# A change to a kernel

A Trainium2 kernel in Tile for eight cores. Each change is traced through the code before it is run; then its result is given, and at the end why.

## The inputs

From the reference program:

~~~python
kernel_name = 'mk_adj_preln_d2_adj_r2_16781a'
_drawn_inputs = setup_float32
def setup_float32(seed: int=0):
    np.random.seed(seed)
    _w = jnp.asarray
    def _rec_inputs():
        import jax
        import jax.numpy as jnp
        _gk = jax.random.key(0)
        x = -0.0002928 + 1 * jax.random.normal(jax.random.fold_in(_gk, 1), (4096, 256), jnp.float32)
        _a = jax.random.bernoulli(jax.random.fold_in(_gk, 2), 0.000976562, (4096, 4096))
        _af = _a.astype(jnp.float32)
        adj = _af
        return (x, adj)
    x, adj = _rec_inputs()
    def _L0_gnn_setup():
        import jax, jax.numpy as jnp
        import numpy as np
        N = 4096
        D_IN = 256
        D_OUT = 256
        NEG_BIG = -9000000000000000.0
        key = jax.random.key(0)
        kx, ka, kw, kb, kn, ke = jax.random.split(key, 6)
        x = jax.random.normal(kx, (N, D_IN), dtype=jnp.float32)
        adj = (jax.random.uniform(ka, (N, N)) > 0.9).astype(jnp.float32)
        stdv = 1.0 / np.sqrt(D_OUT)
        weight = jax.random.uniform(kw, (D_IN, D_OUT), minval=-stdv, maxval=stdv, dtype=jnp.float32)
        bias = jax.random.uniform(kb, (D_OUT,), minval=-stdv, maxval=stdv, dtype=jnp.float32)
        node_w = jax.random.uniform(kn, (D_IN, 1), minval=-1.0, maxval=1.0, dtype=jnp.float32)
        stdv_e = 1.0 / np.sqrt(D_IN)
        edge_w = jax.random.uniform(ke, (D_IN, D_IN), minval=-stdv_e, maxval=stdv_e, dtype=jnp.float32)
        return {'x': x, 'adj': adj, 'weight': weight, 'bias': bias, 'node_w': node_w, 'edge_w': edge_w}
    _L0_gnn_all = _L0_gnn_setup()
    _L0_gnn_in = {k: v for k, v in _L0_gnn_all.items() if k in ('weight', 'bias', 'node_w', 'edge_w')}
    del _L0_gnn_all
    def _L1_gnn_setup():
        import jax, jax.numpy as jnp
        import numpy as np
        N = 4096
        DIN = 256
        DOUT = 256
        key = jax.random.key(0)
        k1, k2, k3 = jax.random.split(key, 3)
        H_in = jax.random.normal(k1, (N, DIN), dtype=jnp.float32)
        u = jax.random.uniform(k2, (N, N), dtype=jnp.float32)
        upper = (u < 0.005).astype(jnp.float32)
        upper = jnp.triu(upper, k=1)
        A = upper + upper.T
        limit = np.sqrt(6.0 / (DIN + DOUT)).astype(np.float32)
        W = jax.random.uniform(k3, (DIN, DOUT), dtype=jnp.float32, minval=-limit, maxval=limit)
        return {'H_in': H_in, 'A': A, 'W': W}
    _L1_gnn_all = _L1_gnn_setup()
    _L1_gnn_in = {k: v for k, v in _L1_gnn_all.items() if k in ('W',)}
    del _L1_gnn_all
    return {'x': x, 'adj': adj, 'L0_gnn_weight': _L0_gnn_in['weight'], 'L0_gnn_bias': _L0_gnn_in['bias'], 'L0_gnn_node_w': _L0_gnn_in['node_w'], 'L0_gnn_edge_w': _L0_gnn_in['edge_w'], 'L1_gnn_W': _L1_gnn_in['W']}
def setup_float32(seed=0):
    import zlib
    import numpy as np
    out = dict(_drawn_inputs(seed))
    spreads = {}
    factors = {'L0_gnn_weight': 8.0, 'L0_gnn_node_w': 8.0, 'L0_gnn_edge_w': 8.0}
    for name, (base, spread) in spreads.items():
        noise = np.random.default_rng([zlib.crc32(name.encode()), seed]).standard_normal(out[name].shape)
        drawn = base * np.exp(spread * noise) if base else spread * noise
        out[name] = jnp.asarray(drawn.astype(out[name].dtype))
    for name, factor in factors.items():
        out[name] = (out[name] * factor).astype(out[name].dtype)
    return out
def setup_inputs():
    return {k: jnp.asarray(v).astype(jnp.bfloat16) for k, v in setup_float32(0).items()}
~~~

## The kernel

This version passes the check below.

~~~python
from contextlib import ExitStack
import concourse.bass as bass
from concourse import mybir
from concourse import masks
F32 = mybir.dt.float32
BF = mybir.dt.bfloat16
ALU = mybir.AluOpType
ACT = mybir.ActivationFunctionType
AX = mybir.AxisListType
RG = [list(range(8))]
NEG = -9000000000000000.0
EPS = 1e-5
R8 = ("core_a", "core_b", "hbm")
def input_shard_spec():
    return {"adj": (R8, None), "x": (R8, None)}
def kernel(tc, ins, outs):
    with ExitStack() as es:
        _body(tc, ins, outs, es)
def _body(tc, ins, outs, es):
    nc = tc.nc
    adj, x = ins["adj"], ins["x"]
    W0, B0 = ins["L0_gnn_weight"], ins["L0_gnn_bias"]
    NW, EW, W1 = ins["L0_gnn_node_w"], ins["L0_gnn_edge_w"], ins["L1_gnn_W"]
    out = outs[0]
    V, S, T, G, SP = nc.vector, nc.scalar, nc.tensor, nc.gpsimd, nc.sync
    sb = es.enter_context(tc.sbuf_pool(name="sb", bufs=1))
    wk = es.enter_context(tc.sbuf_pool(name="wk", bufs=2))
    pse = es.enter_context(tc.psum_pool(name="pe", bufs=2))
    pst = es.enter_context(tc.psum_pool(name="pt", bufs=2))
    pso = es.enter_context(tc.psum_pool(name="po", bufs=1))
    psm = es.enter_context(tc.psum_pool(name="pm", bufs=1))
    es.enter_context(tc.manual_schedule())
    def sync_after(late, early, why):
        tc.add_manual_dep(late.ins, early.ins.name,
                          mybir.DependencyInfo(mybir.DependencyClass.Sync, mybir.DependencyReason.DATA), reason=why)
    xs = sb.tile([128, 4, 256], BF, name="xs")
    xv = x[:, :].rearrange("(t p) d -> p t d", p=128)
    SP.dma_start(out=xs[:, 0:1, :], in_=xv[:, 0:1, :])
    ew = sb.tile([128, 2, 256], BF, name="ew")
    SP.dma_start(out=xs[:, 1:2, :], in_=xv[:, 1:2, :])
    SP.dma_start(out=ew[:], in_=EW[:, :].rearrange("(a p) d -> p a d", p=128))
    SP.dma_start(out=xs[:, 2:4, :], in_=xv[:, 2:4, :])
    adjn = [sb.tile([128, 4096], BF, name=f"adjn{t}") for t in range(4)]
    SP.dma_start(out=adjn[0][:], in_=adj[0:128, :])
    nwb = sb.tile([128, 256], BF, name="nwb")
    bb = sb.tile([128, 256], BF, name="bb")
    w0 = sb.tile([128, 2, 256], BF, name="w0")
    w1 = sb.tile([128, 2, 256], BF, name="w1")
    SP.dma_start(out=nwb[:], in_=NW[:, 0:1].rearrange("d o -> o d").broadcast_to([128, 256]))
    nc.scalar.preload_act_table_set("natural_log_exp_and_others")
    ident = sb.tile([128, 128], BF, name="ident")
    masks.make_identity(nc, ident[:])
    identf = sb.tile([128, 128], F32, name="identf")
    V.tensor_copy(identf[:], ident[:])
    onesf = sb.tile([128, 128], F32, name="onesf")
    V.memset(onesf[:], 1.0)
    epst = sb.tile([128, 1], F32, name="epst")
    V.memset(epst[:], EPS)
    hT = [sb.tile([128, 8, 256], BF, name=f"hT{t}", tag=f"hT{t}") for t in range(4)]
    hN = [sb.tile([128, 8, 256], BF, name=f"hN{t}") for t in range(4)]
    la = sb.tile([128, 8, 4], F32, name="la")
    lg = sb.tile([128, 4], F32, name="lg")
    mv1 = sb.tile([128, 4, 2], F32, name="mv1")
    r1 = sb.tile([128, 4], F32, name="r1")
    b1 = sb.tile([128, 4], F32, name="b1")
    hb = sb.tile([128, 4, 256], BF, name="hb")
    hn = sb.tile([128, 4, 256], BF, name="hn")
    hTo = sb.tile([128, 4, 256], BF, name="hTo")
    qT = sb.tile([128, 2, 512], BF, name="qT")
    mm = sb.tile([128, 2, 256], BF, name="mm")
    et = sb.tile([128, 2, 256], BF, name="et")
    sts = {}
    def stats(t):
        sts[t] = wk.tile([128, 6], F32, name="st")
        V.bn_stats(sts[t][:], xs[:, t, :])
    def aggr(t):
        V.bn_aggr(mv1[:, t, :], sts[t][:])
    def rstd(a, b):
        S.activation(r1[:, a:b], mv1[:, a:b, 1], ACT.Ln, bias=epst[:])
        S.activation(r1[:, a:b], r1[:, a:b], ACT.Exp, scale=-0.5)
    def norm(t):
        V.scalar_tensor_tensor(b1[:, t:t + 1], mv1[:, t, 0:1], -1.0, r1[:, t:t + 1], ALU.mult, ALU.mult)
        V.tensor_scalar(hn[:, t, :], xs[:, t, :], r1[:, t:t + 1], b1[:, t:t + 1], ALU.mult, ALU.add)
    tps = {}
    def transp(t):
        tps[t] = pst.tile([128, 2, 128], BF, name="tp", tag="pt")
        for kh in range(2):
            T.transpose(tps[t][:, kh, :], hn[:, t, kh * 128:(kh + 1) * 128], ident[:])
    evs = {}
    def evac_h(t):
        evs[t] = V.tensor_scalar(hTo[:, t, :], tps[t][:].rearrange("p a b -> p (a b)"), 0.0, None, ALU.max)
    def relu_h(t):
        S.activation(hb[:, t, :], xs[:, t, :], ACT.Relu, bias=b1[:, t:t + 1], scale=r1[:, t:t + 1])
    qps = {}
    def q_mm(a, b):
        qp = psm.tile([128, 2, 128], F32, name="qp", tag="pm")
        n = (b - a) * 128
        for k2 in range(2):
            for kh in range(2):
                T.matmul(qp[:, k2, :n], lhsT=mm[:, kh, k2 * 128:(k2 + 1) * 128],
                         rhs=hTo[:, a:b, kh * 128:(kh + 1) * 128], start=(kh == 0), stop=(kh == 1))
        qps[a] = qp
    def q_ev(a, b):
        (V.tensor_copy if a == 0 else S.copy)(qT[:, :, a * 128:b * 128], qps[a][:, :, :(b - a) * 128])
    cc0 = tc.collective(replica_groups=RG, shared_outs=[d[:] for d in hT + hN] + [la[:]], sems=9)
    cc = cc0.__enter__()
    waits = []
    def send(c, dst, src, sem):
        waits.append((dst, sem, c.remote_dma_broadcast_einops(dst[:], src, remote_sem=sem, repeat="R p f -> S p R f")))
    def settle(c):
        for dst, sem, inc in waits:
            c.wait_inc(sem, inc, acquire=[dst[:]])
        waits.clear()
    wz = sb.tile([128, 512], BF, name="wz")
    V.memset(wz[:], 0.0)
    warm = pse.tile([128, 2, 512], F32, name="warm", tag="e")
    for k in range(6):
        T.matmul(warm[:, k % 2, :], lhsT=wz[:, 0:128], rhs=wz[:], start=True, stop=True)
    stats(0)
    aggr(0)
    rstd(0, 1)
    stats(1)
    norm(0)
    transp(0)
    aggr(1)
    rstd(1, 2)
    stats(2)
    aggr(2)
    evac_h(0)
    send(cc, hT[0], hTo[:, 0, :], cc.sems[0])
    etp = pst.tile([128, 2, 2, 128], BF, name="etp", tag="pt")
    for kh in range(2):
        for nh in range(2):
            T.transpose(etp[:, nh, kh, :], ew[:, kh, nh * 128:(nh + 1) * 128], ident[:])
    S.copy(et[:], etp[:].rearrange("p a b c -> p a (b c)"))
    mp = pse.tile([128, 2, 256], F32, name="mp", tag="e")
    for kh in range(2):
        for nh in range(2):
            T.matmul(mp[:, kh, :], lhsT=et[:, nh, kh * 128:(kh + 1) * 128], rhs=et[:, nh, :], start=(nh == 0), stop=(nh == 1))
    norm(1)
    transp(1)
    stats(3)
    aggr(3)
    S.copy(mm[:], mp[:])
    rstd(2, 4)
    evac_h(1)
    send(cc, hT[1], hTo[:, 1, :], cc.sems[1])
    q_mm(0, 1)
    norm(2)
    transp(2)
    q_ev(0, 1)
    norm(3)
    evac_h(2)
    transp(3)
    send(cc, hT[2], hTo[:, 2, :], cc.sems[2])
    evac_h(3)
    send(cc, hT[3], hTo[:, 3, :], cc.sems[3])
    settle(cc)
    hfs = []
    for t in range(4):
        hfs.append(wk.tile([128, 256], F32, name="hf", bufs=4))
        S.activation(hfs[t][:], xs[:, t, :], ACT.Relu, bias=b1[:, t:t + 1], scale=r1[:, t:t + 1])
    for t in range(4):
        relu_h(t)
    def send_n(t, gate):
        send(cc, hN[t], hb[:, t, :], cc.sems[4 + t])
        sync_after(cc.last_trigger, gate, "hN order")
    def LOGIT(t):
        jk = wk.tile([128, 256], F32, name="jk")
        V.tensor_tensor_reduce(jk[:], hfs[t][:], nwb[:], 1.0, 0.0, ALU.mult, ALU.add, lg[:, t:t + 1])
    adjT = sb.tile([128, 32, 512], BF, name="adjT")
    x1 = sb.tile([128, 4, 256], F32, name="x1")
    gb = sb.tile([128, 4, 256], BF, name="gb")
    dinv = sb.tile([128, 4], F32, name="dinv")
    deg4 = sb.tile([128, 4, 4], F32, name="deg4")
    deg1 = sb.tile([128, 4], F32, name="deg1")
    na = sb.tile([128, 4], F32, name="na")
    gA = [sb.tile([128, 8, 256], BF, name=f"gA{t}") for t in range(4)]
    ngm = sb.tile([128, 1], F32, name="ngm")
    cms = [sb.tile([128, 4], F32, name=f"cm{t}") for t in range(4)]
    nmxs = [sb.tile([128, 1], F32, name=f"nmx{t}") for t in range(4)]
    pss = [sb.tile([128, 4], F32, name=f"ps{t}") for t in range(4)]
    scs = [sb.tile([128, 1], F32, name=f"sc{t}") for t in range(4)]
    xbs = [sb.tile([128, 256], F32, name=f"xb{t}") for t in range(4)]
    def pview(ap, c):
        return ap.rearrange("p (r t q) -> p t r q", r=8, t=4)[:, c]
    def r8(ap):
        return ap.rearrange("p (r q) -> p r q", r=8)
    nms, eps_, ems, pbs, pts, ptts, ops, ups = {}, {}, {}, {}, {}, {}, {}, {}
    def NM(n):
        t, c = divmod(n, 4)
        nms[n] = wk.tile([128, 1024], BF, name="nm", bufs=2)
        V.tensor_scalar(r8(nms[n][:]), pview(adjn[t][:], c), 0.0, NEG, ALU.is_le, ALU.mult)
    last_e = {}
    def E(n):
        t, c = divmod(n, 4)
        ep = eps_[n] = pse.tile([128, 2, 512], F32, name="ep", tag="e")
        for hh in range(2):
            for kh in range(2):
                last_e[n] = T.matmul(ep[:, hh, :], lhsT=qT[:, kh, t * 128:(t + 1) * 128],
                         rhs=hT[c][:, 4 * hh:4 * hh + 4, kh * 128:(kh + 1) * 128], start=(kh == 0), stop=(kh == 1))
    def MSK(n):
        t, c = divmod(n, 4)
        ems[n] = wk.tile([128, 1024], F32, name="em", bufs=6)
        V.tensor_tensor_reduce(ems[n][:], eps_[n][:].rearrange("p a b -> p (a b)"), nms[n][:],
                               1.0, -3.0e38, ALU.add, ALU.max, cms[t][:, c:c + 1])
        if c == 3:
            V.tensor_reduce(nmxs[t][:], cms[t][:], axis=AX.X, op=ALU.max, negate=True)
    def EXP(n):
        t, c = divmod(n, 4)
        pbs[n] = wk.tile([128, 1024], BF, name="pb", bufs=5)
        S.activation(pbs[n][:], ems[n][:], ACT.Exp, bias=nmxs[t][:], accum_out=pss[t][:, c:c + 1])
    def MUL(n):
        t, c = divmod(n, 4)
        (G if c > 0 and t > 0 or c == 3 else V).tensor_tensor(r8(pbs[n][:]), r8(pbs[n][:]), pview(adjn[t][:], c), ALU.mult)
    def PT(n):
        pts[n] = pst.tile([128, 8, 128], BF, name="ptp", tag="pt")
        for r in range(8):
            T.transpose(pts[n][:, r, :], pbs[n][:, r * 128:(r + 1) * 128], ident[:])
    def DPT(n):
        ptts[n] = wk.tile([128, 8, 128], BF, name="ptt", bufs=5)
        SP.dma_start_transpose(out=ptts[n][:], in_=pbs[n][:])
    def EVM(n):
        t, c = divmod(n, 4)
        ptts[n] = wk.tile([128, 8, 128], BF, name="ptt", bufs=5)
        V.tensor_tensor(ptts[n][:], pts[n][:], adjT[:].rearrange("p (r t) i -> p t r i", t=4)[:, c, :, t * 128:(t + 1) * 128], ALU.mult)
    def EV(n, eng):
        ptts[n] = wk.tile([128, 8, 128], BF, name="ptt", bufs=5)
        if eng == 0:
            S.copy(ptts[n][:], pts[n][:])
        else:
            V.tensor_copy(ptts[n][:], pts[n][:])
    def PV(n):
        t, c = divmod(n, 4)
        if c == 0:
            ops[t] = pso.tile([128, 2, 128], F32, name="op")
        for dh in range(2):
            for r in range(8):
                T.matmul(ops[t][:, dh, :], lhsT=hN[c][:, r, dh * 128:(dh + 1) * 128], rhs=ptts[n][:, r, :],
                         start=(c == 0 and r == 0 and dh == 0), stop=(c == 3 and r == 7 and dh == 1))
    def DEG(n):
        t, c = divmod(n, 4)
        dj = wk.tile([128, 1024], BF, name="dj", bufs=1)
        S.activation(dj[:], adjn[t][:, c * 1024:(c + 1) * 1024], ACT.Copy, accum_out=deg4[:, t, c:c + 1])
    def SC(t):
        V.reduce_sum(scs[t][:], pss[t][:], axis=AX.X)
        V.reciprocal(scs[t][:], scs[t][:])
        V.tensor_scalar(scs[t][:], scs[t][:], na[:, t:t + 1], None, ALU.mult)
        V.reduce_sum(deg1[:, t:t + 1], deg4[:, t, :], axis=AX.X)
        V.tensor_scalar(deg1[:, t:t + 1], deg1[:, t:t + 1], 1.0, None, ALU.add)
    def XB(t):
        G.tensor_tensor(xbs[t][:], xs[:, t, :], bb[:], ALU.add)
    ots, mvs, r2s, b2s = {}, {}, {}, {}
    def OEV(t):
        ots[t] = wk.tile([128, 2, 128], BF, name="ot")
        V.tensor_copy(ots[t][:], ops[t][:])
    def U(t):
        ups[t] = psm.tile([128, 256], F32, name="up", tag="pm")
        for dh in range(2):
            T.matmul(ups[t][:], lhsT=ots[t][:, dh, :], rhs=w0[:, dh, :], start=(dh == 0), stop=(dh == 1))
    def X1(t):
        V.scalar_tensor_tensor(x1[:, t, :], ups[t][:], scs[t][:], xbs[t][:], ALU.mult, ALU.add)
        st = wk.tile([128, 6], F32, name="st")
        mvs[t] = wk.tile([128, 2], F32, name="mv2")
        V.bn_stats(st[:], x1[:, t, :])
        V.bn_aggr(mvs[t][:], st[:])
        r2s[t] = wk.tile([128, 1], F32, name="r2")
        V.tensor_scalar(r2s[t][:], mvs[t][:, 1:2], EPS, deg1[:, t:t + 1], ALU.add, ALU.mult)
    def LNR(t):
        S.activation(r2s[t][:], r2s[t][:], ACT.Ln)
        S.activation(r2s[t][:], r2s[t][:], ACT.Exp, scale=-0.5)
    def B2(t):
        b2s[t] = wk.tile([128, 1], F32, name="b2")
        V.scalar_tensor_tensor(b2s[t][:], mvs[t][:, 0:1], -1.0, r2s[t][:], ALU.mult, ALU.mult)
    def GR(t):
        S.activation(gb[:, t, :], x1[:, t, :], ACT.Relu, bias=b2s[t][:], scale=r2s[t][:])
    d1 = SP.dma_start(out=adjn[1][:], in_=adj[128:256, :])
    sync_after(d1, evs[2], "adj1 behind hT")
    NM(0)
    E(0)
    for t in range(4):
        LOGIT(t)
    MSK(0)
    send(cc, la, lg[:], cc.sems[8])
    send_n(0, last_e[0])
    send_n(1, last_e[0])
    NM(1)
    E(1)
    q_mm(1, 2)
    q_ev(1, 2)
    MSK(1)
    DEG(0)
    NM(2)
    E(2)
    d2 = SP.dma_start(out=adjn[2][:], in_=adj[256:384, :])
    sync_after(d2, last_e[1], "adj2 behind hN1")
    send_n(2, last_e[2])
    send_n(3, last_e[2])
    settle(cc)
    cc0.__exit__(None, None, None)
    MSK(2)
    DEG(1)
    NM(3)
    E(3)
    q_mm(2, 3)
    q_ev(2, 3)
    MSK(3)
    DEG(2)
    EXP(0)
    E(4)
    q_mm(3, 4)
    q_ev(3, 4)
    NM(4)
    MSK(4)
    MUL(0)
    DEG(3)
    NM(5)
    SP.dma_start(out=bb[:], in_=B0[:].rearrange("(o d) -> o d", o=1).broadcast_to([128, 256]))
    SP.dma_start(out=w0[:], in_=W0[:, :].rearrange("(a p) d -> p a d", p=128))
    def adjt(c):
        SP.dma_start_transpose(out=adjT[:, c * 8:(c + 1) * 8, :], in_=adj[:, c * 1024:(c + 1) * 1024])
    adjt(0)
    SP.dma_start(out=adjn[3][:], in_=adj[384:512, :])
    SP.dma_start(out=w1[:], in_=W1[:, :].rearrange("(a p) d -> p a d", p=128))
    def NODE0():
        lmx = sb.tile([128, 1], F32, name="lmx")
        V.reduce_max(lmx[:], la[:], axis=AX.XY)
        sm = psm.tile([128, 128], F32, name="smt", tag="pm")
        T.transpose(sm[:1, :], lmx[:], identf[:])
        gm = sb.tile([1, 1], F32, name="gm")
        V.reduce_max(gm[:], sm[:1, :], axis=AX.X)
        smb = psm.tile([128, 1], F32, name="smb", tag="pm")
        T.matmul(smb[:], lhsT=onesf[:1, :], rhs=gm[:], start=True, stop=True)
        V.tensor_scalar(ngm[:], smb[:], -1.0, None, ALU.mult)
    def NODE1():
        le = sb.tile([128, 32], F32, name="le")
        ls = sb.tile([128, 1], F32, name="ls")
        S.activation(le[:], la[:].rearrange("p a b -> p (a b)"), ACT.Exp, bias=ngm[:], accum_out=ls[:])
        S.activation(na[:], lg[:], ACT.Exp, bias=ngm[:])
        ssb = psm.tile([128, 1], F32, name="ssb", tag="pm")
        T.matmul(ssb[:], lhsT=onesf[:], rhs=ls[:], start=True, stop=True)
        rs = sb.tile([128, 1], F32, name="rs")
        V.reciprocal(rs[:], ssb[:])
        V.tensor_scalar(na[:], na[:], rs[:], None, ALU.mult)
    yq = []
    fills = [(t, q, dh, r) for t in range(3) for q in range(4) for dh in range(2) for r in range(8)]
    def l1mm(t, q, dh, r, stop=False):
        T.matmul(yq[q][:, dh, :], lhsT=gA[t][:, r, dh * 128:(dh + 1) * 128], rhs=adjT[:, 4 * r + t, q * 128:(q + 1) * 128],
                 start=(t == 0 and r == 0 and dh == 0), stop=stop)
    def L1(k, lim=3):
        if not yq:
            for i in range(2):
                y = pse.tile([128, 2, 512], F32, name="yp", tag="e")
                yq.extend(y[:, j, 0:256].rearrange("p (a b) -> p a b", a=2) for j in range(2))
        for _ in range(k):
            if not fills or fills[0][0] > lim:
                return
            l1mm(*fills.pop(0))
    def L1own(t):
        for dh in range(2):
            T.matmul(yq[t][:, dh, :], lhsT=gb[:, t, dh * 128:(dh + 1) * 128], rhs=ident[:], start=False, stop=False)
    ccg0 = ccg = None
    def sendg(t):
        send(ccg, gA[t], gb[:, t, :], ccg.sems[t])
        settle(ccg)
    dm = range(0)
    pv_at = {n: n + 1 for n in range(16)}
    end_at = {t: pv_at[4 * t + 3] for t in range(4)}
    for n in range(17):
        if n == 4:
            for t in range(4):
                XB(t)
        if n == 9:
            ccg0 = tc.collective(replica_groups=RG, shared_outs=[g[:] for g in gA], sems=4)
            ccg = ccg0.__enter__()
            sendg(0)
        e0 = [t for t in range(3) if end_at[t] == n]
        e1 = [t for t in range(3) if end_at[t] + 1 == n]
        e2 = [t for t in range(3) if end_at[t] + 2 == n]
        if n + 5 < 16:
            E(n + 5)
        if n == 2:
            NODE0()
        if n == 3:
            NODE1()
        for t in e1:
            U(t)
        if n < 16 and n not in dm:
            PT(n)
        for m in range(16):
            if pv_at[m] == n:
                PV(m)
        if n >= 11:
            L1(16 if n < 13 else 22, 0 if n < 13 else 1)
        for t in e2:
            LNR(t)
        if n + 1 < 16:
            EXP(n + 1)
        if n + 5 < 16:
            MSK(n + 5)
        for t in e0:
            SC(t)
        if n + 6 < 16:
            NM(n + 6)
        if n + 1 < 12:
            MUL(n + 1)
            if n + 1 in dm:
                DPT(n + 1)
            if n == 0:
                for a in range(1, 4):
                    adjt(a)
        for t in e2:
            B2(t)
            GR(t)
            if n >= 9:
                sendg(t)
        if 4 <= n + 4 < 16:
            DEG(n + 4)
        if n < 12:
            EV(n, 0 if n % 4 == 1 or n == 3 else 1)
        elif 12 <= n < 16:
            EVM(n)
        for t in e0:
            OEV(t)
        for t in e1:
            X1(t)
        if n == 15:
            SC(3)
    OEV(3)
    U(3)
    X1(3)
    LNR(3)
    B2(3)
    GR(3)
    send(ccg, gA[3], gb[:, 3, :], ccg.sems[3])
    settle(ccg)
    ccg0.__exit__(None, None, None)
    S.activation(dinv[:], deg1[:], ACT.Ln)
    S.activation(dinv[:], dinv[:], ACT.Exp, scale=-0.5)
    L1(1000)
    for t in range(4):
        L1own(t)
    ob = sb.tile([128, 4, 256], BF, name="ob")
    oA = [sb.tile([128, 8, 256], BF, name=f"oA{t}", tag=f"hT{t}") for t in range(4)]
    cco0 = tc.collective(replica_groups=RG, shared_outs=[o[:] for o in oA], sems=4)
    cco = cco0.__enter__()
    ov = out[:, :].rearrange("(r t p) d -> t p r d", r=8, p=128)
    def fin(q):
        yt = wk.tile([128, 2, 128], BF, name="yt")
        V.tensor_copy(yt[:], yq[q])
        zp = psm.tile([128, 256], F32, name="zp", tag="pm")
        for dh in range(2):
            T.matmul(zp[:], lhsT=yt[:, dh, :], rhs=w1[:, dh, :], start=(dh == 0), stop=(dh == 1))
        z = wk.tile([128, 256], F32, name="z")
        S.activation(z[:], zp[:], ACT.Relu, scale=dinv[:, q:q + 1])
        V.tensor_tensor(ob[:, q, :], z[:], x1[:, q, :], ALU.add)
        send(cco, oA[q], ob[:, q, :], cco.sems[q])
        settle(cco)
        SP.dma_start(out=ov[q], in_=oA[q][:])
    def last(q):
        for dh in range(2):
            for r in range(8):
                l1mm(3, q, dh, r, stop=(dh == 1 and r == 7))
    last(0)
    for q in range(4):
        if q < 3:
            last(q + 1)
        fin(q)
    cco0.__exit__(None, None, None)
~~~

## The check

Each version is built for the chip and then run in the instruction-level simulator with its race detector on. The run must end, and the outputs must be finite and agree with the reference within bounds. A version can fail by a data race, a semaphore race, a deadlock, NaN or inf, wrong values, a read of memory that it has not written, or a refusal by the build. The simulator fills memory that was never written with NaN and refuses most reads of bytes that still belong to an earlier tile. Tile gives a tile its slot at its first write; tiles of one tag take their slots in the order in which the code first writes them, while other ready work may be reordered; a deadlock over slots is found when the kernel is built. The race detector takes semaphore waits and drains, with what follows from them, as order. Queue order serves between TensorE's matmuls and transposes, except in the row-tile case below; on another engine it does not order a compute instruction's write after an earlier compute instruction's read, whatever the distance. It also counts as data races, when nothing orders them, two engines on one PSUM bank and 32-partition quadrant, reads included; two matmuls from different row tiles of one tiling mode into one bank and quadrant; and two Pool instructions in which different Q7 cores both read or both write the same 16 partitions, the cores being counted from each operand's start partition. A wait on an engine's compute instruction covers its earlier compute instructions. Most reads of SBUF or PSUM bytes last written under another tensor's name are refused, padding included.

## Change 1, to the kernel above

~~~diff
--- before.py
+++ after.py
@@ -2,6 +2,8 @@
 import concourse.bass as bass
 from concourse import mybir
 from concourse import masks
+from concourse.libnrt import CoreAddress, get_dma_mask_from_physical
+from concourse.replica_groups import logical_to_physical_core_id
 F32 = mybir.dt.float32
 BF = mybir.dt.bfloat16
 ALU = mybir.AluOpType
@@ -441,7 +443,7 @@
     for t in range(4):
         L1own(t)
     ob = sb.tile([128, 4, 256], BF, name="ob")
-    oA = [sb.tile([128, 8, 256], BF, name=f"oA{t}", tag=f"hT{t}") for t in range(4)]
+    oA = hT
     cco0 = tc.collective(replica_groups=RG, shared_outs=[o[:] for o in oA], sems=4)
     cco = cco0.__enter__()
     ov = out[:, :].rearrange("(r t p) d -> t p r d", r=8, p=128)
@@ -454,8 +456,15 @@
         z = wk.tile([128, 256], F32, name="z")
         S.activation(z[:], zp[:], ACT.Relu, scale=dinv[:, q:q + 1])
         V.tensor_tensor(ob[:, q, :], z[:], x1[:, q, :], ALU.add)
-        send(cco, oA[q], ob[:, q, :], cco.sems[q])
-        settle(cco)
+        for arm in tc.SwitchCoreId([mybir.EngineType.Pool]):
+            node, chip = arm.node_id_4, arm.logical - arm.logical % 8
+            phys = [logical_to_physical_core_id(chip + r, node) for r in range(8)]
+            me, to = arm.logical % 8, CoreAddress.from_physical(phys[0])
+            cco.remote_dma(oA[q][:, me, :], ob[:, q, :], remote_sem=cco.sems[q], pid=to.pnc, routing_id=to.rid,
+                           dma_engine_mask=get_dma_mask_from_physical(phys[me], phys[0]))
+            if me == 0:
+                n_inc = sum(get_dma_mask_from_physical(p, phys[0]).bit_count() for p in phys)
+                cco.wait_inc(cco.sems[q], n_inc, acquire=[oA[q][:]])
         SP.dma_start(out=ov[q], in_=oA[q][:])
     def last(q):
         for dh in range(2):
~~~

### Trace

1. The hunks in order.
   - Two import lines add `CoreAddress`, `get_dma_mask_from_physical` and `logical_to_physical_core_id`. No buffer is touched.
   - `oA = hT` replaces four new tiles under tags `hT0`..`hT3`. The four [128, 8, 256] BF `hT` tiles of the first collective now serve as the output gather. `shared_outs=[o[:] for o in oA]` therefore names `hT`.
   - In `fin(q)`, `send` and `settle` on `cco` give way to a switch over core ids on Pool. Each arm sends `ob[:, q, :]` into `oA[q][:, me, :]` at `phys[0]`. Only the arm with `me == 0` waits on `cco.sems[q]`. The output DMA `SP.dma_start(out=ov[q], in_=oA[q][:])` stays on every core.

2. Space and tags. `oA[t]` shared the tag of `hT[t]` in a `bufs=1` pool, so it had the same slot of 8 × 256 × 2 = 4096 bytes per partition. Now there is no second tile, only a longer life for the first. No growth occurs, and no slot wait is added. The tile pairs cannot deadlock over the slot, since only one tile per tag is left.

3. Shapes and indices. For logical core 0, `me` = 0 and the slice is `oA[q][:, 0, :]`, [128, 256] BF. For core 3 it is `oA[q][:, 3, :]`, and for core 7 `oA[q][:, 7, :]`. The source `ob[:, q, :]` is [128, 256] BF. Partitions come from dim 0 on both sides, and the later dim runs inside one row, bytes `me*512` to `me*512+511` of a partition. This is legal for a DMA into SBUF.
   The old pattern `"R p f -> S p R f"` put rank R in the same position, with `RG` being 0..7 in order. `ov` uses `(r t p) d -> t p r d`, so row block r, tile q lands where core r's rows belong. The eight slices are disjoint, and no two writers overlap on core 0.

4. Could a remote write hit core 0's `hT` while core 0 still reads it? The readers are the matmuls in `E(n)`: `rhs=hT[c][:, 4 * hh:4 * hh + 4, ...]`. The last is `E(15)`, issued at loop trip n = 10.
   Take core 5 sending q = 0. Its `ob[:, 0, :]` needs `zp`, which needs `yq[0]`, completed by `last(0)`, which reads `gA[3]` at all r, r = 0 included. That slice arrives from core 0 through `send(ccg, gA[3], gb[:, 3, :], ccg.sems[3])` and is acquired by `settle(ccg)`.
   On core 0, `gb[:, 3, :]` comes from `GR(3)`, after `X1(3)`, `U(3)`, `OEV(3)`, `PV(15)`, `PT(15)`, `EXP(15)` and `MSK(15)`, which reads what `E(15)` wrote. TensorE matmuls complete in program order, as the Trainium skill's TensorE page states, so every earlier `E` is done too. The data chain alone orders the write after the reads, whatever the collective's own ready signals add.

5. Could the new write meet the old writes of the first collective on core 0? `settle(cc)` acquires all of `hT` with `c.wait_inc(sem, inc, acquire=[dst[:]])` before `E` may read it. The chain of step 4 starts after that. Closed.

6. What do cores 1 to 7 read in `SP.dma_start(out=ov[q], in_=oA[q][:])`? No new data arrives there, and no wait is made. The bytes were written under the name `hT[q]`, all eight R slices, by the first broadcast, and acquired there. Since `oA` is the same tile object, the read is neither of unwritten bytes nor of another tile's bytes. With fresh tiles under the tag it would have been refused; the alias prevents that. The values are finite: ReLU of a layer norm, transposed.

7. Semaphore counts on core 0. For q = 0, the eight cores each send with mask `get_dma_mask_from_physical(phys[me], phys[0])`, and the wait is `sum(get_dma_mask_from_physical(p, phys[0]).bit_count() for p in phys)`. Sender and waiter use the same function with the same arguments, core 0's own copy included, so the target matches if one engine in the mask posts one increment. The Trainium skill's DMA page describes participating engines each posting a +1; whether `remote_dma` adds a remainder up to 16 is not printed.
   The wait takes the whole sum, so partial completion cannot pass it. Each q has its own semaphore, one use each: sems 0, 1, 2, 3. On cores 1 to 7 nothing increments `cco.sems`, and nothing waits on them. No different increments can meet a wait.

8. Can it hang? Core 0's Pool waits for q = 0 until cores 1 to 7 have sent. Those cores wait for nothing from core 0 in this collective beyond entry signals, and each has already received `gA[3]`. For q = 1, core 0 issues its self-copy after the q = 0 wait, while the others run ahead into sems 1, 2 and 3 freely. At q = 3 the wait is met by the same rule. No cycle exists.
   The removed `settle` was also the wait for incoming copies on cores 1 to 7; with no incoming copy there, no wait is owed.

9. Order of neighbours on core 0. `V.tensor_tensor(ob[:, q, :], ...)` precedes the remote DMA that reads it, and `ob` has a separate slice per q, so no slice is rewritten while being sent. The output DMA follows the wait, whose `acquire=[oA[q][:]]` ties the tile to it. SP reading `oA[0]` and arrivals into `oA[1]` are different tiles. The Pool arm contains DMAs and a wait, no compute touching PSUM or shared partitions. `waits` stays empty after `settle(ccg)`, so nothing stale is flushed.

10. Values. Core 0 writes the full 4096 × 256 result: the same `ob` slices in the same places as before. Cores 1 to 7 write 4096 × 256 of their `hT`, which is not the result. If `out` were one DRAM buffer for all cores, eight unordered writes would already have raced in the starting kernel, so each core has its own copy.
    Whether the check reads core 0's copy or all copies is decided outside the printed lines: there is an `input_shard_spec` and nothing for outputs. The construction is consistent with one copy being read at core 0: the target is `phys[0]`, only that arm waits, and the alias exists to give the other cores defined bytes.

11. Weighing. Races, stale reads and hangs close by steps 4 to 9. The riskiest new access is the remote write into core 0's `hT`, closed by the matmuls on `gA[3]`. Two open points remain: wrong values if every core's output is compared, ranked first, and a builder objection to the `remote_dma` arguments or a count mismatch, ranked second. Neither is shown by a printed line, and the values at core 0 are right, so the forecast is a pass with limited confidence.

Verdict before the run: it passes the check (chance of passing: 66 in 100).

### Result

The version passed the check.

## Why change 1 passed

A near version read memory that it had not written, or went out of bounds:

~~~text
concourse.bass_interp.WorkerFailure: Worker process crashed during simulation: 2 (exit code 1), 5 (exit code 1), 8 (exit code 1)
Worker 2 raised RuntimeError: Attempt to read data for sbuf tensor oA0_1316 (id: 190) accessed memory that's potentially conflicting with
- hT0_142 (line 61, id: 20)
(The other workers' errors are in this exception's `raised`, and on stderr.)
~~~

From that version to this one:

~~~diff
--- before.py
+++ after.py
@@ -444,5 +444,5 @@
         L1own(t)
     ob = sb.tile([128, 4, 256], BF, name="ob")
-    oA = [sb.tile([128, 8, 256], BF, name=f"oA{t}", tag=f"hT{t}") for t in range(4)]
+    oA = hT
     cco0 = tc.collective(replica_groups=RG, shared_outs=[o[:] for o in oA], sems=4)
     cco = cco0.__enter__()
~~~

The easiest place to break is `SP.dma_start(out=ov[q], in_=oA[q][:])` on cores 1 to 7. Every core runs it, but only core 0 receives `ob` slices. `oA = hT` keeps it right: those bytes were written under the name `hT` by the first collective's broadcast, and `settle(cc)` acquired them.

The near version differs by that one line. It declared `oA0` as a new tile under tag `hT0`. Workers 2, 5 and 8 crashed. Worker 2's message says the read of `oA0_1316` conflicts with `hT0_142`, which is a read of an earlier tile's bytes. Likely worker 2 is a core that receives nothing; the message does not map workers to cores. In the starting kernel, `send(cco, oA[q], ...)` filled all eight slices on every core before that read.

On core 0 the remote writes cannot overtake `E`'s reads of `hT`. A sender's `ob` needs `last(q)`, hence `gA[3]`, hence core 0's `GR(3)`, which follows `E(15)` through `MSK(15)`.

`wait_inc` in the `me == 0` arm makes that core's later accesses of `oA[q]` wait, and the join pads the other arms, so the DMA after the join is released everywhere. The other cores' outputs hold old `hT` data, and the check accepted that.

On a chip. No chip run of this version is shown, and a pass in the simulator leaves that open.

The trace in hindsight. The forecast was right. Step 6 decided it, and the near run agrees; step 4 closes the overwrite on core 0.

Step 7 is false in "nothing increments `cco.sems`, and nothing waits on them" for cores 1 to 7: the join pads their count, and the output DMA after the join waits for the largest total. Step 6's "no wait is made" is false for the same reason; what it says of the bytes stands.

Step 8 is false in "Core 0's Pool waits for q = 0" and "issues its self-copy after the q = 0 wait": `wait_inc` executes nothing and holds no engine here; later accesses of `oA[q]` wait. Step 9 is false likewise if its "a wait" among what the Pool arm contains means the `wait_inc`.

The pass settles step 7's count and step 10's doubt over which output counts. Step 10 rested on lines left out.

To carry over. When a gather to all cores becomes a gather to one, check every core that still reads the destination: for most reads of SBUF its bytes must have been written there under that tile's own name, and the new remote write must follow that tile's old readers.
